# A change to a kernel

A Trainium2 kernel in raw Bass. Each change is traced through the code before it is run; then its result is given, and at the end why.

## The inputs

From the reference program:

~~~python
kernel_name = 'mk_flamingo_gated_d2_seqx_r8_f5a1db'
~~~

The reference program's inputs, by name, type and shape:

~~~text
x: float32 [2, 256, 512]
ctx_4096: float32 [2, 512, 512]
mask_SxS2_bk0: bool [256, 512]
g_xattn: float32 [2]
g_ffn: float32 [2]
L0_xattn_x1_scale: float32 [1]
L0_xattn_x1_zp: float32 [1]
L0_xattn_x2_scale: float32 [1]
L0_xattn_x2_zp: float32 [1]
L0_ffn_W_base: float32 [512, 512]
L0_ffn_b_base: float32 [512]
L0_ffn_enc0: float32 [32, 512]
L0_ffn_enc1: float32 [8, 512]
L0_ffn_coefs0: float32 [3, 512, 32]
L0_ffn_coefs1: float32 [3, 512, 8]
L0_ffn_mask0: bool [3, 512, 32]
L0_ffn_mask1: bool [3, 512, 8]
L1_xattn_w_q: float32 [512, 512]
L1_xattn_w_k: float32 [128, 512]
L1_xattn_w_v: float32 [128, 512]
L1_xattn_w_out: float32 [512, 512]
L1_ffn_w_gate: float32 [1376, 512]
L1_ffn_w_up: float32 [1376, 512]
L1_ffn_w_down: float32 [512, 1376]
~~~

## The kernel

This version passes the check below. Parts that the changes do not touch are left out, as marked.

~~~python
from contextlib import ExitStack
import numpy as np
import concourse.bass as bass
from concourse import mybir
P = 128
B, SQ, SK, D = 2, 256, 512, 512
NT = B * SQ // P
KT = D // P
NH, DH, NG = 32, 16, 8
HG = NH // NG
ST = SK // P
NTERM = 6
Q_TERMS = ((0, 1, 2), (3, 4), (5,))
NPICK = 2
KS = NTERM * DH
KM = KS + 3
FF = 1376
FT = -(-FF // P)
FCH = ((0, 512), (512, 512), (1024, FF - 1024))
NE, R0, R1 = 3, 32, 8
RR = R0 + R1
VW = 32
NCHUNK = NT * NG
NSC = NCHUNK // 4
ROUND = 12582912.0
HIDE = -(2.0 ** 127)
EPS = 1e-5
RSQRT_SEED = 520464379.0
ROOT_G = -0.5 / (2.0 / 3.0) ** 0.4
F32, BF16, I32, U8, U32 = (mybir.dt.float32, mybir.dt.bfloat16, mybir.dt.int32, mybir.dt.uint8, mybir.dt.uint32)
ALU = mybir.AluOpType
ACT = mybir.ActivationFunctionType
AX = mybir.AxisListType
LN_PARTS = 6
LAG_T = 11
LAG_PV = 25
PREPARATION = [
    ("scalars",), ("products",), ("warm", 0, 1, 60), ("xstats", 0), ("warm", 0, 4, 10), ("ln0", 0, 1), ("ln0", 0, 2), ("ln0", 0, 3),
    ("cquant", 0), ("ln0", 0, 4), ("ln0", 0, 5), ("ln0q", 0), ("adapters",), ("csum", 0), ("q1T", 0), ("r", 0),
    ("p", 0), ("ln1", 0, 0), ("ln1", 0, 1), ("ln1", 0, 2), ("ln1", 0, 3), ("xstats", 1), ("xstats", 2),
    ("xstats", 3), ("ln1", 0, 4), ("ln0", 1, 1), ("vt",), ("vones",), ("ln0", 1, 2), ("ln0", 1, 3),
    ("warm", 0, 0, 42), ("ln0", 1, 4), ("ln0", 1, 5), ("ln0q", 1), ("ln1", 0, 5), ("ln0r", 1), ("pick",),
    ("ln0", 2, 5), ("we",), ("k", 0, 0), ("k", 0, 1), ("k", 0, 2), ("mask",), ("ln0q", 2), ("bias", 0), ("q1T", 1),
    ("k", 0, 3), ("v", 1, 0), ("hT", 0, 1), ("k", 1, 0), ("y0", 0, 0), ("y0", 0, 1), ("ksplit", 0), ("r", 1),
    ("y0", 0, 2), ("y0", 0, 3), ("y0up", 0), ("fabs", 0, 0), ("k", 1, 1), ("ln2", 0, 0), ("k", 1, 2), ("ln2", 0, 1),
    ("v", 1, 1), ("fabs", 0, 1), ("ln2", 0, 2), ("k", 1, 3), ("ln2", 0, 3), ("fabs", 0, 2), ("fabs", 0, 3),
    ("ln2", 0, 4), ("p", 1), ("ln0r", 2), ("ln2", 0, 5), ("fsum", 0), ("fscale", 0),
    ("fround", 0, 0), ("fclamp", 0, 0), ("ln1", 1, 0), ("ln1", 1, 1), ("ln1", 1, 2), ("fround", 0, 1),
    ("fclamp", 0, 1), ("ln1", 1, 3), ("hT", 0, 2), ("warm", 0, 2, 10), ("ln1", 1, 4), ("fround", 0, 2),
    ("fternary", 0, 0), ("fternary", 0, 1), ("ln1", 1, 5), ("q", 0, 0), ("fclamp", 0, 2), ("q1T", 2), ("qsplit", 0),
    ("q", 0, 1), ("q", 0, 2), ("q", 0, 3), ("v", 0, 0), ("bias", 1), ("hT", 1, 1), ("v", 1, 2),
    ("v", 1, 3), ("fround", 0, 3), ("cquant", 1), ("y0", 1, 0), ("y0", 1, 1), ("y0", 1, 2), ("y0", 1, 3),
    ("y0up", 1), ("ln2", 1, 0), ("ln2", 1, 1), ("qpick", 0, 0), ("qpick", 0, 1), ("ln2", 1, 2), ("ln2", 1, 3),
    ("v", 0, 1), ("v", 0, 2), ("ln2", 1, 4), ("v", 0, 3), ("ln2", 1, 5), ("ksplit", 1), ("fclamp", 0, 3),
    ("hT", 1, 2), ("fternary", 0, 2), ("csum", 1), ("r", 2), ("p", 2),
]
FILL = {
    1: [("fternary", 0, 3)], 2: [("q", 1, 0)], 4: [("q", 1, 1)], 5: [("q", 1, 2), ("ln0", 3, 5)], 6: [("ln0q", 3)],
    9: [("vcopy", 0), ("vcopy", 1)], 10: [("q", 1, 3)], 11: [("ln0r", 3)], 12: [("ln1", 2, 0)],
    13: [("ln1", 2, 1), ("warm", 0, 3, 10)], 14: [("q1T", 3)], 16: [("r", 3)], 17: [("fload", 1)],
    19: [("ln1", 2, 2)], 24: [("ln1", 2, 3), ("ln1", 2, 4), ("qsplit", 1)], 25: [("ln1", 2, 5)],
    26: [("p", 3), ("fabs", 1, 0)], 27: [("bias", 2), ("fabs", 1, 1)], 28: [("hT", 2, 1), ("keepT",)],
    30: [("fabs", 1, 2), ("y0", 2, 0), ("y0", 2, 1), ("fabs", 1, 3), ("y0", 2, 2), ("y0", 2, 3)],
    32: [("y0up", 2), ("fsum", 1)], 38: [("fscale", 1), ("fround", 1, 0)],
# ... lines 65 to 68 left out
    49: [("ln1", 3, 1), ("aT", 0, 1), ("y1", 0, 0), ("ln1", 3, 2), ("y1", 0, 1)],
    50: [("fclamp", 1, 3), ("y1", 0, 2), ("fternary", 1, 3)], 51: [("ln1", 3, 3), ("y1", 0, 3), ("y1up", 0)],
    52: [("ln1", 3, 4)], 53: [("hT", 2, 2)], 54: [("q", 2, 0), ("q", 2, 1)], 55: [("q", 2, 2), ("fload", 2)],
    56: [("q", 2, 3), ("ln1", 3, 5), ("qsplit", 2)],
    58: [("fabs", 2, 0), ("ln3", 0, 0), ("bias", 3), ("ln3", 0, 1), ("ln3", 0, 2), ("hT", 3, 1)],
    59: [("ln3", 0, 3), ("ln3", 0, 4), ("ln3", 0, 5), ("ln3", 0, 6)],
    60: [("fabs", 2, 1), ("y0", 3, 0), ("fabs", 2, 2)], 61: [("y0", 3, 1)],
# ... lines 76 to 79 left out
    77: [("ffactors", 0), ("ln2", 3, 5)], 78: [("gu", 0, 1, 1), ("oT", 3)],
    80: [("hT", 3, 2), ("gu", 0, 2, 0), ("fclamp", 2, 0)], 81: [("fclamp", 2, 1), ("hidden", 0, 1)],
    82: [("q", 3, 0), ("q", 3, 1), ("fround", 2, 3), ("aT", 1, 0)], 83: [("aT", 1, 1)],
    84: [("y1", 1, 0), ("q", 3, 2), ("q", 3, 3), ("gu", 0, 2, 1), ("qsplit", 3), ("y1", 1, 1)],
    86: [("y1", 1, 2), ("y1", 1, 3), ("y1up", 1)], 89: [("hidden", 0, 2), ("ln3", 1, 0)],
    90: [("ln3", 1, 1), ("fternary", 2, 0)], 91: [("fclamp", 2, 2), ("fq", 0, 0), ("fq", 0, 1)], 94: [("oT", 4)],
    99: [("fclamp", 2, 3)], 104: [("fternary", 2, 1), ("fternary", 2, 2)], 105: [("fq", 0, 2), ("fq", 0, 3)],
# ... lines 87 to 109 left out
}
CLAMPED = (2,)
S_BANKS, T_BANKS = 3, 2
KEEP_FROM = 8
KEEP_ST = (0, 2)
def by_keep(c, s):
    return c >= KEEP_FROM and s in KEEP_ST
def blocks(t):
    return ((0, 4), (4, 8), (8, FT)) if t == NT - 1 else ((0, 8), (8, FT))
def schedule():
    s = list(PREPARATION)
    steps = 4 * NCHUNK
    for j in range(max(FILL) + 1):
        if 0 <= j < steps:
            s.append(("s", j))
        if 4 <= j < steps + 4:
            if j % 4 < 2:
                s.append(("maxsplit", j // 4 - 1, j % 4))
        if (j - LAG_T + 1) % 4 == 0 and 0 <= (j - LAG_T + 1) // 4 < NCHUNK:
            s.append(("m", (j - LAG_T + 1) // 4))
        if 0 <= j - LAG_T < steps:
            s.append(("t", (j - LAG_T) // 4, (j - LAG_T) % 4))
            if by_keep((j - LAG_T) // 4, (j - LAG_T) % 4):
# ... lines 133 to 142 left out
def drain_stage(use):
    kind = use[0]
    other = {"k": "ksplit", "q": "qsplit", "v": "vcopy", "y0": "y0up", "y1": "y1up", "y2": "y2up", "o": "oev"}
    if kind in other:
        return (other[kind],) + use[1:]
    return {"we": ("we",), "g": ("gu",) + use[1:] + (0,), "u": ("hidden",) + use[1:]}.get(kind, use)
def psum_uses(stages):
# ... lines 150 to 153 left out
    def take(use, now, banks):
        drained_at = at[drain_stage(use)]
        if now < at[("s", 0)] < drained_at:
            banks = late if drained_at < at[("t", 0, 0)] else late[T_BANKS:]
        i = min(banks, key=lambda b: busy_until[b])
        if busy_until[i] >= now and spare and banks is pool:
            i = min(spare, key=lambda b: busy_until[b])
        assert busy_until[i] < now or use[0] == "we", f"no bank is free for {use}"
        where[use] = (i, count[i])
        count[i] += 1
        busy_until[i] = at[drain_stage(use)]
    for now, stage in enumerate(stages):
        kind = stage[0]
# ... lines 167 to 170 left out
        elif kind == "t":
            spare = []
            take(stage, now, [S_BANKS + (ST * stage[1] + stage[2]) % T_BANKS])
        elif kind == "m":
            take(stage, now, pool)
        elif kind == "pv" and stage[2] == 0:
            take(("o", stage[1]), now, pool)
        elif kind == "tail":
# ... lines 179 to 184 left out
        elif kind in ("k", "v", "q", "y0", "y1", "y2"):
            if stage[2] == 0:
                take(stage[:2], now, pool)
        elif kind in ("warm", "vt", "csum", "q1T", "r", "p", "hT", "oT", "aT", "f1T", "f2T", "fscale", "qpick", "keepT"):
            take(stage, now, pool)
    return where
def gated_blocks_kernel(nc, x_in, ctx_in, ctxT_in, mask_in, scalars_in, wT_in, bias_in, enc_in, coef_in,
                        cmask_in, dft_in, wqT_in, wkvT_in, woT_in, wg_in, wu_in, wd_in, out):
    SCHEDULE = schedule()
    USE = psum_uses(SCHEDULE)
    ctx = ExitStack()
    with ctx:
        def sb(name, shape, dt):
            return ctx.enter_context(nc.sbuf_tensor(name, shape, dt))
        def sem(name):
            return ctx.enter_context(nc.semaphore(name))
        bank = [ctx.enter_context(nc.psum_tensor(f"bank{i}", [P, 512], F32)) for i in range(8)]
# ... lines 202 to 205 left out
        wT = sb("wT", [P, KT, D], F32)
        wqT = sb("wqT", [P, KT, D], F32)
        woT = sb("woT", [P, KT, D], F32)
        vp = sb("vp", [P, B * ST, NG, VW], F32)
        kst = sb("kst", [P, B, NG, SK], BF16)
        qst = sb("qst", [P, 2, NH, P], BF16)
        maskb = sb("maskb", [P, SQ // P, SK], BF16)
        ident_f = sb("ident_f", [P, P], F32)
        ident_b = sb("ident_b", [P, HG, P], BF16)
        ones_f = sb("ones_f", [P, P], F32)
        ones_b = sb("ones_b", [P, P], BF16)
        bias = sb("bias", [P, D], F32)
        tern = [sb(f"ternary{i}", [P, n], BF16) for i, n in enumerate((KT * FF, KT * FF, FT * D))]
        stage_w = sb("stage_w", [P, FT * D], F32)
        big = sb("big", [P, 4 * ST * 512], F32)
        ctx_n = big[:, 0:B * KT * D].rearrange("p (b k n) -> p b k n", b=B, k=KT)
        ctx_T = big[:, B * KT * D:2 * B * KT * D].rearrange("p (b k n) -> p b k n", b=B, k=KT)
        pt = big[:, :].rearrange("p (g s n) -> p g s n", g=4, s=ST)
        hid = sb("hid", [P, KT * D + 64], F32)
        dft = hid[:, 0:KT * D].rearrange("p (k n) -> p k n", k=KT)
# ... lines 226 to 229 left out
        wkvT = mixed[:, :].rearrange("p (w k n) -> p w k n", w=2, k=KT)
# ... lines 231 to 234 left out
        hT = sb("hT", [P, KT, P], F32)
# ... lines 236 to 239 left out
        q1, q1T = hq, hqT
# ... lines 241 to 249 left out
        minus = junk[0:KM - KS, 0:1, :]
        early = qst[:, 1, :, :].rearrange("p a b -> p (a b)").bitcast(F32)
        enc = early[:, 0:D]
        vt_sb = early[:, D:2 * D]
        coef = early[:, 2 * D:2 * D + KT * NE * RR].rearrange("p (k e r) -> p k e r", k=KT, e=NE)
        coef_rows = coef.rearrange("p k e r -> p k (e r)")
        cmask = early[:, 3 * D:3 * D + KT * NE * RR // 4].bitcast(U8).rearrange("p (k e r) -> p k e r", k=KT, e=NE)
        mask_u8 = early[:, 3 * D + P:3 * D + P + SQ // P * SK // 4].bitcast(U8).rearrange("p (a s) -> p a s", s=SK)
# ... lines 258 to 262 left out
        RS1, RS2, ZC1, ZC2, ALPHA, NAZ1, NAZ2, KZZ, WPROD, WDT, WOUT = range(11)
        rowt = sb("rowt", [P, 1], F32)
        unround = sb("unround", [P, 2], F32)
        mx = sb("mx", [P, 3, 3, HG], F32)
        mx_top = mx[:, :, :, :].rearrange("p c k h -> p (c k h)").bitcast(BF16).rearrange(
            "p (c k h two) -> p c k h two", c=3, k=3, two=2)[:, :, :, :, 1]
        rec = sb("rec", [P, HG, 4], F32)
        fs = sb("fs", [P, 2, 12], F32)
        wsum = sb("wsum", [P, 3, 4], F32)
# ... lines 272 to 274 left out
        q_dram = [nc.dram_tensor(f"q_parts{t}", (3, DH, NH * P), BF16, kind="Internal").ap() for t in range(NT)]
        k_dram = [nc.dram_tensor(f"k_parts{b}", (3, DH, NG * SK), BF16, kind="Internal").ap() for b in range(B)]
        ld_x = [sem(f"x_loaded{t}") for t in range(NT)]
        ld_scal, ld_dft, ld_coef, ld_wT, ld_wq, ld_wkv, ld_wo, ld_mask, ld_bias = (
            sem(n + "_loaded") for n in ("scalars", "dft", "coefs", "wT", "wq", "wkv", "wo", "mask", "bias"))
        ld_enc = sem("enc_loaded")
        enc_cleared = sem("enc_cleared")
        ld_ctx0 = [sem(f"ctx0_loaded{k}") for k in range(KT)]
        ld_ctx1 = sem("ctx1_loaded")
        ld_ctxT0 = [sem(f"ctxT0_loaded{k}") for k in range(KT)]
        ld_ctxT1 = sem("ctxT1_loaded")
        ld_ffn = [sem(f"ffn_loaded{w}") for w in range(3)]
        parts_stored = [sem(f"parts_stored{i}") for i in range(3)]
        k_stacked = [sem(f"k_stacked{b}") for b in range(B)]
        q_stacked = [sem(f"q_stacked{t}") for t in range(NT)]
        out_stored = sem("out_stored")
        consts_ready = sem("consts_ready")
        ones_ready = sem("ones_ready")
        vones_ready = sem("vones_ready")
        minus_ready = sem("minus_ready")
        kones_ready = sem("kones_ready")
# ... lines 296 to 318 left out
        part2_ready = sem("part2_ready")
        part3_ready = sem("part3_ready")
        max_halved = sem("max_halved")
        max_split = sem("max_split")
        pv_done = sem("pv_done")
        hq_ready = sem("hq_ready")
        gate_squared = sem("gate_squared")
        hid_q_ready = sem("hid_q_ready")
# ... lines 327 to 333 left out
        pool_step = sem("pool_step")
        def free_bank(pe, use):
            i, before = USE[use]
            if before:
                pe.wait_ge(drained[i], before)
            return bank[i]
        def bank_at(pe, use, k):
            return free_bank(pe, use) if k == 0 else bank[USE[use][0]]
        def fill(use):
            return filled[USE[use][0]]
        def drain(use):
            return drained[USE[use][0]]
        def wait_filled(eng, use):
            i, before = USE[use]
            eng.wait_ge(filled[i], before + 1)
            return bank[i]
        def wait_drained(eng, use):
            i, before = USE[use]
            eng.wait_ge(drained[i], before + 1)
        def tb(t):
            return t // (SQ // P), t % (SQ // P)
        WFF = ((wg_in, KT * FF), (wu_in, KT * FF), (wd_in, FT * D))
        def piece(w, i):
            n = WFF[w][1] // 4
            return slice(i * n, (i + 1) * n)
        HT_ORDER = [s for s in SCHEDULE if s[0] == "hT"]
        HT_READER = {s: (("y0", s[1]) if s[2] == 1 else ("q", s[1])) for s in HT_ORDER}
        LN_H = [s for s in SCHEDULE if s[0] in ("ln1", "ln2") and s[2] == LN_PARTS - 1]
        KEEPS = [s for s in SCHEDULE if s[0] == "keep"]
        SPLITS = [s for s in SCHEDULE if s[0] in ("ksplit", "qsplit")]
        block = ctx.enter_context(nc.Block())
        @block.sync
        def _(sp):
            sp.dma_start(x[:, 0, :], x_in[:, 0, :]).then_inc(ld_x[0], 16)
            for k in range(KT):
                sp.dma_start(ctx_n[:, 0, k], ctx_in[0, :, k]).then_inc(ld_ctx0[k], 16)
            sp.dma_start(wkvT, wkvT_in).then_inc(ld_wkv, 16)
            for k in range(KT):
                sp.dma_start(ctx_T[:, 0, k], ctxT_in[0, :, k]).then_inc(ld_ctxT0[k], 16)
            sp.dma_start(coef, coef_in).then_inc(ld_coef, 16)
            sp.dma_start(cmask, cmask_in).then_inc(ld_coef, 16)
            sp.dma_start(dft, dft_in).then_inc(ld_dft, 16)
            sp.wait_ge(enc_cleared, 1)
            for half in range(2):
                sp.dma_start(enc[64 * half:64 * half + RR, :], enc_in).then_inc(ld_enc, 16)
            sp.dma_start(wT[:, :, :], wT_in).then_inc(ld_wT, 16)
            sp.dma_start(bias[:, :], bias_in.partition_broadcast(P)).then_inc(ld_bias, 16)
            for t in range(1, NT):
                sp.dma_start(x[:, t, :], x_in[:, t, :]).then_inc(ld_x[t], 16)
            sp.dma_start(wqT[:, :, :], wqT_in).then_inc(ld_wq, 16)
            sp.dma_start(mask_u8, mask_in).then_inc(ld_mask, 16)
            sp.dma_start(ctx_T[:, 1], ctxT_in[1]).then_inc(ld_ctxT1, 16)
            sp.dma_start(ctx_n[:, 1], ctx_in[1]).then_inc(ld_ctx1, 16)
            sp.wait_ge(minus_ready, 1)
            for b in range(B):
                sp.dma_start(kst[KS:KM, b, :, :], minus.broadcast_to([KM - KS, NG, SK])).then_inc(kones_ready, 16)
            sp.dma_start(stage_w[:, 0:WFF[0][1]], WFF[0][0]).then_inc(ld_ffn[0], 16)
            sp.dma_start(woT[:, :, :], woT_in).then_inc(ld_wo, 16)
            for stage in SCHEDULE:
                kind = stage[0]
                if kind in ("ksplit", "qsplit"):
                    n, i = SPLITS.index(stage), stage[1]
                    dram, done = (k_dram[i], k_stacked[i]) if kind == "ksplit" else (q_dram[i], q_stacked[i])
                    for part in range(3):
                        if part == 0:
                            wait_drained(sp, (kind[0], i))
                        else:
                            sp.wait_ge((part2_ready, part3_ready)[part - 1], n + 1)
                        sp.dma_start(dram[part].rearrange("d (g n) -> g d n", g=NG),
                                     parts[:, part, :]).then_inc(parts_stored[part], 16)
                    if kind == "qsplit" and i >= 2:
                        wait_filled(sp, ("t", NG * (i - 2) + NG - 1, ST - 1))
                    if kind == "qsplit" and i == 1:
                        wait_filled(sp, ("we", KT - 1))
                        sp.wait_ge(mask_ready, SQ // P)
                    if kind == "ksplit":
                        for part in range(3):
                            sp.wait_ge(parts_stored[part], 16 * (n + 1))
                        for term, count in ((0, 3), (3, 2), (5, 1)):
                            sp.dma_start(kst[term * DH:(term + count) * DH, i, :, :],
                                         dram[0:count].rearrange("a d n -> (a d) n")).then_inc(done, 16)
                    else:
                        h0 = 0 if i else NPICK * HG
                        for part, terms in enumerate(Q_TERMS):
                            sp.wait_ge(parts_stored[part], 16 * (n + 1))
                            for term in terms:
                                sp.dma_start(qst[term * DH:(term + 1) * DH, i % 2, h0:NH, :],
                                             dram[part, :, h0 * P:NH * P]).then_inc(done, 16)
                elif kind == "y2up":
                    t = stage[1]
                    wait_drained(sp, ("y2", t))
                    sp.dma_start(out[t * P:(t + 1) * P, :], x[:, t, :]).then_inc(out_stored, 16)
            sp.wait_ge(out_stored, 16 * NT)
        @block.gpsimd
        def _(pool):
# ... lines 429 to 436 left out
            nc.gpsimd.affine_select(out=ident_f[:, :], in_=ident_f[:, :], compare_op=ALU.not_equal, fill=1.0, base=0,
                                    pattern=[[-1, P]], channel_multiplier=1).then_inc(pool_step, 1)
            pool.wait_ge(pool_step, 2)
            nc.gpsimd.tensor_copy(ident_b[:, 0, :], ident_f[:, :]).then_inc(consts_ready, 1)
            nc.gpsimd.tensor_copy(ident_b[:, 1, :], ident_f[:, :]).then_inc(consts_ready, 1)
            pool.wait_ge(consts_ready, 2)
            nc.gpsimd.tensor_copy(ident_b[:, 2:4, :].rearrange("p a b -> p (a b)").bitcast(U32),
                                  ident_b[:, 0:2, :].rearrange("p a b -> p (a b)").bitcast(U32)).then_inc(pool_step, 1)
            pool.wait_ge(pool_step, 3)
            for stage in SCHEDULE:
                kind = stage[0]
                if kind == "pick":
# ... lines 449 to 456 left out
                    for part in range(3):
                        for term in range(NTERM):
                            if term not in Q_TERMS[part]:
                                nc.gpsimd.memset(pick[:, :, part, term, :], 0.0).then_inc(pick_ready, 1)
                    pool.wait_ge(pick_ready, 2 * NTERM)
                elif kind == "vones":
                    nc.gpsimd.memset(vp[:, :, :, :], 0.0).then_inc(pool_step, 1)
                    pool.wait_ge(pool_step, 4)
                    nc.gpsimd.memset(vp[:, :, :, DH:DH + 1], 1.0).then_inc(vones_ready, 1)
                elif kind == "keep":
                    c, i = stage[1:]
# ... lines 468 to 519 left out
        def _(pe):
            mm, tr = nc.tensor.matmul, nc.tensor.transpose
            for stage in SCHEDULE:
                kind, t = stage[0], (stage[1] if len(stage) > 1 else 0)
                b, nt = tb(t)
                if kind == "warm":
                    pe.wait_ge(ones_ready, 2)
                    o = free_bank(pe, stage)
                    for n in range(stage[3]):
                        i = mm(o[:, 0:P], ones_b[:, :], ones_b[:, :], start=True, stop=True)
                        if n >= stage[3] - 2:
                            i.then_inc((fill(stage), drain(stage))[n - stage[3] + 2], 1)
                elif kind == "vt":
                    pe.wait_ge(adapters_ready, 1)
                    pe.wait_ge(ld_dft, 16)
                    o = free_bank(pe, stage)
                    for k in range(0, KT, 2):
                        for half in range(2):
                            i = mm(o[64 * half:64 * (half + 1), :], coef_rows[:, k + half, 0:64], dft[:, k + half, :], start=(k == 0),
                                   stop=(k == KT - 2))
                    i.then_inc(fill(stage), 1)
                elif kind == "we":
                    pe.wait_ge(ld_enc, 32)
# ... lines 543 to 614 left out
                elif kind == "k":
                    k = stage[2]
                    o = bank_at(pe, ("k", t), k)
                    if k == 0:
                        pe.wait_ge(ld_wkv, 16)
                    pe.wait_ge(ld_ctxT1 if t else ld_ctxT0[k], 16)
                    i = mm(o[:, :], wkvT[:, 0, k, :], ctx_T[:, t, k, :], start=(k == 0), stop=(k == KT - 1))
                    if k == KT - 1:
                        i.then_inc(fill(("k", t)), 1)
                elif kind == "v":
                    c = stage[2]
                    o = bank_at(pe, ("v", t), c)
                    if c == 0:
                        pe.wait_ge(ld_wkv, 16)
                    for k in range(KT):
                        if c == 0:
                            pe.wait_ge(ld_ctxT1 if t else ld_ctxT0[k], 16)
                        i = mm(o[:, c * P:(c + 1) * P], ctx_T[:, t, k, c * P:(c + 1) * P], wkvT[:, 1, k, :],
                               start=(k == 0), stop=(k == KT - 1))
                    if c == ST - 1:
# ... lines 635 to 639 left out
                elif kind == "s":
# ... lines 641 to 650 left out
                    o = free_bank(pe, stage)
                    mm(o[:, :], qst[0:KS, tile % 2, g * HG + hh, :], kst[0:KS, tb(tile)[0], g, :], start=True,
                       stop=True).then_inc(fill(stage), 1)
                elif kind == "m":
                    c = stage[1]
                    pe.wait_ge(max_split, c + 1)
                    o = free_bank(pe, stage)
                    for hh in range(HG):
                        i = mm(o[KS:KM, hh * P:(hh + 1) * P], mx_top[:, c % 3, :, hh], ident_b[:, 0, :], start=True, stop=True)
                    i.then_inc(fill(stage), 1)
                elif kind == "t":
                    c, s = stage[1:]
                    tile, g = c // NG, c % NG
                    b, nt = tb(tile)
                    if s == 0:
                        wait_drained(pe, ("m", c))
                        if c == 0:
                            pe.wait_ge(kones_ready, 16 * B)
                            pe.wait_ge(pool_step, 3)
                            pe.wait_ge(mask_ready, SQ // P)
                    o = free_bank(pe, stage)
                    i = mm(o[:, :], kst[0:KM, b, g, s * P:(s + 1) * P],
                           qst[0:KM, tile % 2, g * HG:(g + 1) * HG, :], start=True, stop=by_keep(c, s))
                    if not by_keep(c, s):
                        i = mm(o[:, :], maskb[:, nt, s * P:(s + 1) * P], ident_b[:, :, :], start=False, stop=True)
                    i.then_inc(fill(stage), 1)
                elif kind == "keepT":
                    pe.wait_ge(mask_ready, SQ // P)
# ... lines 679 to 760 left out
        def _(act):
# ... lines 762 to 765 left out
            for stage in SCHEDULE:
# ... lines 767 to 845 left out
                elif kind == "fternary" and stage[2] not in CLAMPED:
# ... lines 847 to 849 left out
                    act.wait_ge(unround_ready, 2)
                    fn(tern[w][:, piece(w, i)], stage_w[:, piece(w, i)], ACT.Tanh, scale=16.0,
                       bias=unround[:, 0:1]).then_inc(ternary_ready, 1)
                elif kind == "m":
                    c = stage[1]
                    o = wait_filled(act, stage)
                    fn(qst[KS:KM, c // NG % 2, c % NG * HG:(c % NG + 1) * HG, :],
                       o[KS:KM, :].rearrange("p (h n) -> p h n", h=HG), ACT.Copy).then_inc(drain(stage), 1)
                elif kind == "t":
                    c, s = stage[1:]
                    o = wait_filled(act, stage)
# ... lines 861 to 911 left out
        def _(dve):
            v = nc.vector
            steps, last = [0], {}
            def link(chain, i):
                steps[0] += 1
                last[chain] = steps[0]
                i.then_inc(dve_step, 1)
            def after(chain):
                dve.wait_ge(dve_step, last[chain])
# ... lines 921 to 955 left out
            def before(stage, kind):
                s = [a for a in SCHEDULE[:SCHEDULE.index(stage)] if a[0] == kind]
                return s[-1] if s else None
            link("hidden", v.memset(hid_qs[0][:, FF:FT * P], 0.0))
            after("hidden")
            for stage in SCHEDULE:
                kind, t = stage[0], (stage[1] if len(stage) > 1 else 0)
# ... lines 963 to 1009 left out
                        v.tensor_scalar(ctx_n[:, t, k, :], ctx_n[:, t, k, :], 255.0, ROUND, ALU.min,
                                        ALU.add).then_inc(ctx_rounded, 1)
                elif kind == "we":
                    dve.wait_ge(ld_wT, 16)
                    for k in range(KT):
                        o = wait_filled(dve, ("we", k))
                        v.tensor_tensor(wT[:, k, :], o[:, :], wT[:, k, :], ALU.add).then_inc(drain(("we", k)), 1)
                elif kind == "csum":
                    o = wait_filled(dve, stage)
# ... lines 1019 to 1074 left out
                elif kind == "s":
# ... lines 1076 to 1080 left out
                    elif j == 0:
                        dve.wait_ge(kones_ready, 16 * B)
                    if hh == 0 and c >= 3:
                        wait_filled(dve, ("m", c - 3))
                    v.tensor_tensor_reduce(junk[:, j % 2, :], o[:, :], maskb[:, tb(c // NG)[1], :], 1.0, HIDE, ALU.add, ALU.max,
                                           mx[:, c % 3, 0, hh:hh + 1]).then_inc(drain(stage), 1)
                elif kind == "oT":
                    sc = stage[1]
                    ov = wait_filled(dve, stage)[:, :].rearrange("p (h g s) -> p h g s", h=HG, g=4)
                    if sc >= 2:
                        wait_filled(dve, ("aT", sc // 2 - 1, sc % 2))
                    link("oT", v.reciprocal(rec[:, :, :], ov[:, :, :, DH]))
                    dst = attn[:, (sc % 2) * 256:(sc % 2 + 1) * 256].rearrange("p (g h d) -> p h g d", g=4, h=HG)
# ... lines 1094 to 1205 left out
def inverse_transform():
    j = np.arange(D)
    m = np.empty((D, D))
    m[0] = 1 / np.sqrt(D)
    for k in range(1, (D - 1) // 2 + 1):
        m[2 * k - 1] = np.sqrt(2 / D) * np.cos(2 * np.pi * k * j / D)
        m[2 * k] = np.sqrt(2 / D) * np.sin(2 * np.pi * k * j / D)
    m[D - 1] = (-1.0) ** j / np.sqrt(D)
    return (0.5 * m).astype(np.float32)
def rows_on_partitions(a):
    return a.reshape(-1, P, a.shape[-1]).transpose(1, 0, 2)
def kernel(**inputs):
# ... lines 1218 to 1223 left out
    coefs = np.concatenate([a["L0_ffn_coefs0"], a["L0_ffn_coefs1"]], axis=2)
# ... lines 1225 to 1247 left out
    t = {k: nc.dram_tensor(f"in_{k}", v.shape, mybir.dt.from_np(v.dtype), kind="ExternalInput").ap()
         for k, v in arrays.items()}
    out = nc.dram_tensor("out", (B * SQ, D), F32, kind="ExternalOutput").ap()
# ... lines 1251 to 1256 left out
~~~

## The check

Each version is built for the chip and then run in the instruction-level simulator with its race detector on. The run must end, and the outputs must be finite and agree with the reference within bounds. A version can fail by a data race, a semaphore race, a deadlock, NaN or inf, wrong values, a read of memory that it has not written, or a refusal by the build. The simulator fills memory that was never written with NaN and refuses most reads of bytes that still belong to an earlier tile.

## Change 1, to the kernel above

~~~diff
--- before.py
+++ after.py
@@ -27,38 +27,44 @@
 EPS = 1e-5
 RSQRT_SEED = 520464379.0
 ROOT_G = -0.5 / (2.0 / 3.0) ** 0.4
-F32, BF16, I32, U8, U32 = (mybir.dt.float32, mybir.dt.bfloat16, mybir.dt.int32, mybir.dt.uint8, mybir.dt.uint32)
+F32, BF16, I32, U8, U16 = (mybir.dt.float32, mybir.dt.bfloat16, mybir.dt.int32, mybir.dt.uint8, mybir.dt.uint16)
 ALU = mybir.AluOpType
 ACT = mybir.ActivationFunctionType
 AX = mybir.AxisListType
 LN_PARTS = 6
+LAG_M = 7
 LAG_T = 11
 LAG_PV = 25
 PREPARATION = [
+    ("load_x", 0), ("load_ctx", 0), ("load_ctx", 1), ("load_ctx", 2), ("load_ctx", 3), ("load_wkv",),
+    ("load_ctxT", 0), ("load_ctxT", 1), ("load_ctxT", 2), ("load_ctxT", 3), ("load_adapters",), ("load_dft", 0),
+    ("load_dft", 1), ("load_enc",), ("load_wT", 0), ("load_wT", 1), ("load_wT", 2), ("load_wT", 3), ("load_bias",),
+    ("load_x", 1), ("load_x", 2), ("load_x", 3), ("load_wq",), ("load_mask",), ("load_ctxT", 4), ("load_ctxT", 5),
+    ("load_ctxT", 6), ("load_ctxT", 7), ("load_ctx", 4), ("load_ones",), ("load_gate",), ("load_wo",),
     ("scalars",), ("products",), ("warm", 0, 1, 60), ("xstats", 0), ("warm", 0, 4, 10), ("ln0", 0, 1), ("ln0", 0, 2), ("ln0", 0, 3),
     ("cquant", 0), ("ln0", 0, 4), ("ln0", 0, 5), ("ln0q", 0), ("adapters",), ("csum", 0), ("q1T", 0), ("r", 0),
     ("p", 0), ("ln1", 0, 0), ("ln1", 0, 1), ("ln1", 0, 2), ("ln1", 0, 3), ("xstats", 1), ("xstats", 2),
     ("xstats", 3), ("ln1", 0, 4), ("ln0", 1, 1), ("vt",), ("vones",), ("ln0", 1, 2), ("ln0", 1, 3),
     ("warm", 0, 0, 42), ("ln0", 1, 4), ("ln0", 1, 5), ("ln0q", 1), ("ln1", 0, 5), ("ln0r", 1), ("pick",),
     ("ln0", 2, 5), ("we",), ("k", 0, 0), ("k", 0, 1), ("k", 0, 2), ("mask",), ("ln0q", 2), ("bias", 0), ("q1T", 1),
-    ("k", 0, 3), ("v", 1, 0), ("hT", 0, 1), ("k", 1, 0), ("y0", 0, 0), ("y0", 0, 1), ("ksplit", 0), ("r", 1),
+    ("k", 0, 3), ("v", 1, 0), ("hT", 0, 1), ("k", 1, 0), ("y0", 0, 0), ("y0", 0, 1), ("ksplit", 0), ("kstack", 0), ("r", 1),
     ("y0", 0, 2), ("y0", 0, 3), ("y0up", 0), ("fabs", 0, 0), ("k", 1, 1), ("ln2", 0, 0), ("k", 1, 2), ("ln2", 0, 1),
     ("v", 1, 1), ("fabs", 0, 1), ("ln2", 0, 2), ("k", 1, 3), ("ln2", 0, 3), ("fabs", 0, 2), ("fabs", 0, 3),
     ("ln2", 0, 4), ("p", 1), ("ln0r", 2), ("ln2", 0, 5), ("fsum", 0), ("fscale", 0),
     ("fround", 0, 0), ("fclamp", 0, 0), ("ln1", 1, 0), ("ln1", 1, 1), ("ln1", 1, 2), ("fround", 0, 1),
     ("fclamp", 0, 1), ("ln1", 1, 3), ("hT", 0, 2), ("warm", 0, 2, 10), ("ln1", 1, 4), ("fround", 0, 2),
-    ("fternary", 0, 0), ("fternary", 0, 1), ("ln1", 1, 5), ("q", 0, 0), ("fclamp", 0, 2), ("q1T", 2), ("qsplit", 0),
+    ("fternary", 0, 0), ("fternary", 0, 1), ("ln1", 1, 5), ("q", 0, 0), ("fclamp", 0, 2), ("q1T", 2), ("qsplit", 0), ("qstack", 0),
     ("q", 0, 1), ("q", 0, 2), ("q", 0, 3), ("v", 0, 0), ("bias", 1), ("hT", 1, 1), ("v", 1, 2),
     ("v", 1, 3), ("fround", 0, 3), ("cquant", 1), ("y0", 1, 0), ("y0", 1, 1), ("y0", 1, 2), ("y0", 1, 3),
     ("y0up", 1), ("ln2", 1, 0), ("ln2", 1, 1), ("qpick", 0, 0), ("qpick", 0, 1), ("ln2", 1, 2), ("ln2", 1, 3),
-    ("v", 0, 1), ("v", 0, 2), ("ln2", 1, 4), ("v", 0, 3), ("ln2", 1, 5), ("ksplit", 1), ("fclamp", 0, 3),
+    ("v", 0, 1), ("v", 0, 2), ("ln2", 1, 4), ("v", 0, 3), ("ln2", 1, 5), ("ksplit", 1), ("kstack", 1), ("fclamp", 0, 3),
     ("hT", 1, 2), ("fternary", 0, 2), ("csum", 1), ("r", 2), ("p", 2),
 ]
 FILL = {
     1: [("fternary", 0, 3)], 2: [("q", 1, 0)], 4: [("q", 1, 1)], 5: [("q", 1, 2), ("ln0", 3, 5)], 6: [("ln0q", 3)],
     9: [("vcopy", 0), ("vcopy", 1)], 10: [("q", 1, 3)], 11: [("ln0r", 3)], 12: [("ln1", 2, 0)],
     13: [("ln1", 2, 1), ("warm", 0, 3, 10)], 14: [("q1T", 3)], 16: [("r", 3)], 17: [("fload", 1)],
-    19: [("ln1", 2, 2)], 24: [("ln1", 2, 3), ("ln1", 2, 4), ("qsplit", 1)], 25: [("ln1", 2, 5)],
+    19: [("ln1", 2, 2)], 24: [("ln1", 2, 3), ("ln1", 2, 4), ("qsplit", 1), ("qstack", 1)], 25: [("ln1", 2, 5)],
     26: [("p", 3), ("fabs", 1, 0)], 27: [("bias", 2), ("fabs", 1, 1)], 28: [("hT", 2, 1), ("keepT",)],
     30: [("fabs", 1, 2), ("y0", 2, 0), ("y0", 2, 1), ("fabs", 1, 3), ("y0", 2, 2), ("y0", 2, 3)],
     32: [("y0up", 2), ("fsum", 1)], 38: [("fscale", 1), ("fround", 1, 0)],
@@ -69,7 +75,7 @@
     49: [("ln1", 3, 1), ("aT", 0, 1), ("y1", 0, 0), ("ln1", 3, 2), ("y1", 0, 1)],
     50: [("fclamp", 1, 3), ("y1", 0, 2), ("fternary", 1, 3)], 51: [("ln1", 3, 3), ("y1", 0, 3), ("y1up", 0)],
     52: [("ln1", 3, 4)], 53: [("hT", 2, 2)], 54: [("q", 2, 0), ("q", 2, 1)], 55: [("q", 2, 2), ("fload", 2)],
-    56: [("q", 2, 3), ("ln1", 3, 5), ("qsplit", 2)],
+    56: [("q", 2, 3), ("ln1", 3, 5), ("qsplit", 2), ("qstack", 2)],
     58: [("fabs", 2, 0), ("ln3", 0, 0), ("bias", 3), ("ln3", 0, 1), ("ln3", 0, 2), ("hT", 3, 1)],
     59: [("ln3", 0, 3), ("ln3", 0, 4), ("ln3", 0, 5), ("ln3", 0, 6)],
     60: [("fabs", 2, 1), ("y0", 3, 0), ("fabs", 2, 2)], 61: [("y0", 3, 1)],
@@ -80,7 +86,7 @@
     77: [("ffactors", 0), ("ln2", 3, 5)], 78: [("gu", 0, 1, 1), ("oT", 3)],
     80: [("hT", 3, 2), ("gu", 0, 2, 0), ("fclamp", 2, 0)], 81: [("fclamp", 2, 1), ("hidden", 0, 1)],
     82: [("q", 3, 0), ("q", 3, 1), ("fround", 2, 3), ("aT", 1, 0)], 83: [("aT", 1, 1)],
-    84: [("y1", 1, 0), ("q", 3, 2), ("q", 3, 3), ("gu", 0, 2, 1), ("qsplit", 3), ("y1", 1, 1)],
+    84: [("y1", 1, 0), ("q", 3, 2), ("q", 3, 3), ("gu", 0, 2, 1), ("qsplit", 3), ("qstack", 3), ("y1", 1, 1)],
     86: [("y1", 1, 2), ("y1", 1, 3), ("y1up", 1)], 89: [("hidden", 0, 2), ("ln3", 1, 0)],
     90: [("ln3", 1, 1), ("fternary", 2, 0)], 91: [("fclamp", 2, 2), ("fq", 0, 0), ("fq", 0, 1)], 94: [("oT", 4)],
     99: [("fclamp", 2, 3)], 104: [("fternary", 2, 1), ("fternary", 2, 2)], 105: [("fq", 0, 2), ("fq", 0, 3)],
@@ -110,6 +116,9 @@
 }
 CLAMPED = (2,)
 S_BANKS, T_BANKS = 3, 2
+MROWS = 3
+TQ = 32
+NQB = P // TQ
 KEEP_FROM = 8
 KEEP_ST = (0, 2)
 def by_keep(c, s):
@@ -125,8 +134,8 @@
         if 4 <= j < steps + 4:
             if j % 4 < 2:
                 s.append(("maxsplit", j // 4 - 1, j % 4))
-        if (j - LAG_T + 1) % 4 == 0 and 0 <= (j - LAG_T + 1) // 4 < NCHUNK:
-            s.append(("m", (j - LAG_T + 1) // 4))
+        if (j - LAG_M) % 4 == 0 and 0 <= (j - LAG_M) // 4 < NCHUNK:
+            s.append(("m", (j - LAG_M) // 4))
         if 0 <= j - LAG_T < steps:
             s.append(("t", (j - LAG_T) // 4, (j - LAG_T) % 4))
             if by_keep((j - LAG_T) // 4, (j - LAG_T) % 4):
@@ -171,8 +180,6 @@
         elif kind == "t":
             spare = []
             take(stage, now, [S_BANKS + (ST * stage[1] + stage[2]) % T_BANKS])
-        elif kind == "m":
-            take(stage, now, pool)
         elif kind == "pv" and stage[2] == 0:
             take(("o", stage[1]), now, pool)
         elif kind == "tail":
@@ -211,7 +218,7 @@
         qst = sb("qst", [P, 2, NH, P], BF16)
         maskb = sb("maskb", [P, SQ // P, SK], BF16)
         ident_f = sb("ident_f", [P, P], F32)
-        ident_b = sb("ident_b", [P, HG, P], BF16)
+        ident_b = sb("ident_b", [P, 1, P], BF16)
         ones_f = sb("ones_f", [P, P], F32)
         ones_b = sb("ones_b", [P, P], BF16)
         bias = sb("bias", [P, D], F32)
@@ -263,9 +270,11 @@
         RS1, RS2, ZC1, ZC2, ALPHA, NAZ1, NAZ2, KZZ, WPROD, WDT, WOUT = range(11)
         rowt = sb("rowt", [P, 1], F32)
         unround = sb("unround", [P, 2], F32)
-        mx = sb("mx", [P, 3, 3, HG], F32)
+        mx = sb("mx", [P, 3, 4, HG], F32)
+        mx_all = mx[:, :, :, :].rearrange("p c k h -> p (c k h)").bitcast(U16).rearrange("p (c n) -> p c n", c=3)
         mx_top = mx[:, :, :, :].rearrange("p c k h -> p (c k h)").bitcast(BF16).rearrange(
-            "p (c k h two) -> p c k h two", c=3, k=3, two=2)[:, :, :, :, 1]
+            "p (c k h two) -> p c k h two", c=3, k=4, two=2)[:, :, :, :, 1]
+        mturn = sb("mturn", [P, MROWS, TQ], U16)
         rec = sb("rec", [P, HG, 4], F32)
         fs = sb("fs", [P, 2, 12], F32)
         wsum = sb("wsum", [P, 3, 4], F32)
@@ -275,14 +284,15 @@
         q_dram = [nc.dram_tensor(f"q_parts{t}", (3, DH, NH * P), BF16, kind="Internal").ap() for t in range(NT)]
         k_dram = [nc.dram_tensor(f"k_parts{b}", (3, DH, NG * SK), BF16, kind="Internal").ap() for b in range(B)]
         ld_x = [sem(f"x_loaded{t}") for t in range(NT)]
-        ld_scal, ld_dft, ld_coef, ld_wT, ld_wq, ld_wkv, ld_wo, ld_mask, ld_bias = (
-            sem(n + "_loaded") for n in ("scalars", "dft", "coefs", "wT", "wq", "wkv", "wo", "mask", "bias"))
+        ld_scal, ld_coef, ld_wq, ld_wkv, ld_wo, ld_mask, ld_bias = (
+            sem(n + "_loaded") for n in ("scalars", "coefs", "wq", "wkv", "wo", "mask", "bias"))
         ld_enc = sem("enc_loaded")
+        ld_dft = [sem(f"dft_loaded{i}") for i in range(KT // 2)]
+        ld_wT = [sem(f"wT_loaded{k}") for k in range(KT)]
         enc_cleared = sem("enc_cleared")
         ld_ctx0 = [sem(f"ctx0_loaded{k}") for k in range(KT)]
         ld_ctx1 = sem("ctx1_loaded")
-        ld_ctxT0 = [sem(f"ctxT0_loaded{k}") for k in range(KT)]
-        ld_ctxT1 = sem("ctxT1_loaded")
+        ld_ctxT = [sem(f"ctxT_loaded{i}") for i in range(B * KT)]
         ld_ffn = [sem(f"ffn_loaded{w}") for w in range(3)]
         parts_stored = [sem(f"parts_stored{i}") for i in range(3)]
         k_stacked = [sem(f"k_stacked{b}") for b in range(B)]
@@ -319,7 +329,10 @@
         part2_ready = sem("part2_ready")
         part3_ready = sem("part3_ready")
         max_halved = sem("max_halved")
+        max_padded = sem("max_padded")
         max_split = sem("max_split")
+        max_turned = sem("max_turned")
+        max_placed = [sem(f"max_placed{i}") for i in range(MROWS)]
         pv_done = sem("pv_done")
         hq_ready = sem("hq_ready")
         gate_squared = sem("gate_squared")
@@ -364,36 +377,47 @@
         block = ctx.enter_context(nc.Block())
         @block.sync
         def _(sp):
-            sp.dma_start(x[:, 0, :], x_in[:, 0, :]).then_inc(ld_x[0], 16)
-            for k in range(KT):
-                sp.dma_start(ctx_n[:, 0, k], ctx_in[0, :, k]).then_inc(ld_ctx0[k], 16)
-            sp.dma_start(wkvT, wkvT_in).then_inc(ld_wkv, 16)
-            for k in range(KT):
-                sp.dma_start(ctx_T[:, 0, k], ctxT_in[0, :, k]).then_inc(ld_ctxT0[k], 16)
-            sp.dma_start(coef, coef_in).then_inc(ld_coef, 16)
-            sp.dma_start(cmask, cmask_in).then_inc(ld_coef, 16)
-            sp.dma_start(dft, dft_in).then_inc(ld_dft, 16)
-            sp.wait_ge(enc_cleared, 1)
-            for half in range(2):
-                sp.dma_start(enc[64 * half:64 * half + RR, :], enc_in).then_inc(ld_enc, 16)
-            sp.dma_start(wT[:, :, :], wT_in).then_inc(ld_wT, 16)
-            sp.dma_start(bias[:, :], bias_in.partition_broadcast(P)).then_inc(ld_bias, 16)
-            for t in range(1, NT):
-                sp.dma_start(x[:, t, :], x_in[:, t, :]).then_inc(ld_x[t], 16)
-            sp.dma_start(wqT[:, :, :], wqT_in).then_inc(ld_wq, 16)
-            sp.dma_start(mask_u8, mask_in).then_inc(ld_mask, 16)
-            sp.dma_start(ctx_T[:, 1], ctxT_in[1]).then_inc(ld_ctxT1, 16)
-            sp.dma_start(ctx_n[:, 1], ctx_in[1]).then_inc(ld_ctx1, 16)
-            sp.wait_ge(minus_ready, 1)
-            for b in range(B):
-                sp.dma_start(kst[KS:KM, b, :, :], minus.broadcast_to([KM - KS, NG, SK])).then_inc(kones_ready, 16)
-            sp.dma_start(stage_w[:, 0:WFF[0][1]], WFF[0][0]).then_inc(ld_ffn[0], 16)
-            sp.dma_start(woT[:, :, :], woT_in).then_inc(ld_wo, 16)
             for stage in SCHEDULE:
-                kind = stage[0]
-                if kind in ("ksplit", "qsplit"):
+                kind, i = stage[0], (stage[1] if len(stage) > 1 else 0)
+                if kind == "load_x":
+                    sp.dma_start(x[:, i, :], x_in[:, i, :]).then_inc(ld_x[i], 16)
+                elif kind == "load_ctx":
+                    if i < KT:
+                        sp.dma_start(ctx_n[:, 0, i], ctx_in[0, :, i]).then_inc(ld_ctx0[i], 16)
+                    else:
+                        sp.dma_start(ctx_n[:, 1], ctx_in[1]).then_inc(ld_ctx1, 16)
+                elif kind == "load_ctxT":
+                    sp.dma_start(ctx_T[:, i // KT, i % KT], ctxT_in[i // KT, :, i % KT]).then_inc(ld_ctxT[i], 16)
+                elif kind == "load_wkv":
+                    sp.dma_start(wkvT, wkvT_in).then_inc(ld_wkv, 16)
+                elif kind == "load_adapters":
+                    sp.dma_start(coef, coef_in).then_inc(ld_coef, 16)
+                    sp.dma_start(cmask, cmask_in).then_inc(ld_coef, 16)
+                elif kind == "load_dft":
+                    sp.dma_start(dft[:, 2 * i:2 * i + 2], dft_in[:, 2 * i:2 * i + 2]).then_inc(ld_dft[i], 16)
+                elif kind == "load_enc":
+                    sp.wait_ge(enc_cleared, 1)
+                    for half in range(2):
+                        sp.dma_start(enc[64 * half:64 * half + RR, :], enc_in).then_inc(ld_enc, 16)
+                elif kind == "load_wT":
+                    sp.dma_start(wT[:, i, :], wT_in[:, i]).then_inc(ld_wT[i], 16)
+                elif kind == "load_bias":
+                    sp.dma_start(bias[:, :], bias_in.partition_broadcast(P)).then_inc(ld_bias, 16)
+                elif kind == "load_wq":
+                    sp.dma_start(wqT[:, :, :], wqT_in).then_inc(ld_wq, 16)
+                elif kind == "load_mask":
+                    sp.dma_start(mask_u8, mask_in).then_inc(ld_mask, 16)
+                elif kind == "load_ones":
+                    sp.wait_ge(minus_ready, 1)
+                    for b in range(B):
+                        sp.dma_start(kst[KS:KM, b, :, :], minus.broadcast_to([KM - KS, NG, SK])).then_inc(kones_ready, 16)
+                elif kind == "load_gate":
+                    sp.dma_start(stage_w[:, 0:WFF[0][1]], WFF[0][0]).then_inc(ld_ffn[0], 16)
+                elif kind == "load_wo":
+                    sp.dma_start(woT[:, :, :], woT_in).then_inc(ld_wo, 16)
+                elif kind in ("ksplit", "qsplit"):
                     n, i = SPLITS.index(stage), stage[1]
-                    dram, done = (k_dram[i], k_stacked[i]) if kind == "ksplit" else (q_dram[i], q_stacked[i])
+                    dram = k_dram[i] if kind == "ksplit" else q_dram[i]
                     for part in range(3):
                         if part == 0:
                             wait_drained(sp, (kind[0], i))
@@ -401,12 +425,16 @@
                             sp.wait_ge((part2_ready, part3_ready)[part - 1], n + 1)
                         sp.dma_start(dram[part].rearrange("d (g n) -> g d n", g=NG),
                                      parts[:, part, :]).then_inc(parts_stored[part], 16)
-                    if kind == "qsplit" and i >= 2:
+                elif kind in ("kstack", "qstack"):
+                    i = stage[1]
+                    n = SPLITS.index((kind[0] + "split", i))
+                    dram, done = (k_dram[i], k_stacked[i]) if kind == "kstack" else (q_dram[i], q_stacked[i])
+                    if kind == "qstack" and i >= 2:
                         wait_filled(sp, ("t", NG * (i - 2) + NG - 1, ST - 1))
-                    if kind == "qsplit" and i == 1:
+                    if kind == "qstack" and i == 1:
                         wait_filled(sp, ("we", KT - 1))
                         sp.wait_ge(mask_ready, SQ // P)
-                    if kind == "ksplit":
+                    if kind == "kstack":
                         for part in range(3):
                             sp.wait_ge(parts_stored[part], 16 * (n + 1))
                         for term, count in ((0, 3), (3, 2), (5, 1)):
@@ -419,6 +447,12 @@
                             for term in terms:
                                 sp.dma_start(qst[term * DH:(term + 1) * DH, i % 2, h0:NH, :],
                                              dram[part, :, h0 * P:NH * P]).then_inc(done, 16)
+                elif kind == "m":
+                    c = stage[1]
+                    sp.wait_ge(max_turned, c + 1)
+                    for qb in range(NQB):
+                        sp.dma_start(qst[KS:KM, c // NG % 2, c % NG * HG:(c % NG + 1) * HG, qb * TQ:(qb + 1) * TQ],
+                                     mturn[qb * TQ + 1:qb * TQ + 1 + 2 * 3 * HG:2, c % MROWS, :].bitcast(BF16)).then_inc(max_placed[c % MROWS], 16)
                 elif kind == "y2up":
                     t = stage[1]
                     wait_drained(sp, ("y2", t))
@@ -438,11 +472,6 @@
                                     pattern=[[-1, P]], channel_multiplier=1).then_inc(pool_step, 1)
             pool.wait_ge(pool_step, 2)
             nc.gpsimd.tensor_copy(ident_b[:, 0, :], ident_f[:, :]).then_inc(consts_ready, 1)
-            nc.gpsimd.tensor_copy(ident_b[:, 1, :], ident_f[:, :]).then_inc(consts_ready, 1)
-            pool.wait_ge(consts_ready, 2)
-            nc.gpsimd.tensor_copy(ident_b[:, 2:4, :].rearrange("p a b -> p (a b)").bitcast(U32),
-                                  ident_b[:, 0:2, :].rearrange("p a b -> p (a b)").bitcast(U32)).then_inc(pool_step, 1)
-            pool.wait_ge(pool_step, 3)
             for stage in SCHEDULE:
                 kind = stage[0]
                 if kind == "pick":
@@ -461,7 +490,7 @@
                     pool.wait_ge(pick_ready, 2 * NTERM)
                 elif kind == "vones":
                     nc.gpsimd.memset(vp[:, :, :, :], 0.0).then_inc(pool_step, 1)
-                    pool.wait_ge(pool_step, 4)
+                    pool.wait_ge(pool_step, 3)
                     nc.gpsimd.memset(vp[:, :, :, DH:DH + 1], 1.0).then_inc(vones_ready, 1)
                 elif kind == "keep":
                     c, i = stage[1:]
@@ -531,9 +560,9 @@
                             i.then_inc((fill(stage), drain(stage))[n - stage[3] + 2], 1)
                 elif kind == "vt":
                     pe.wait_ge(adapters_ready, 1)
-                    pe.wait_ge(ld_dft, 16)
                     o = free_bank(pe, stage)
                     for k in range(0, KT, 2):
+                        pe.wait_ge(ld_dft[k // 2], 16)
                         for half in range(2):
                             i = mm(o[64 * half:64 * (half + 1), :], coef_rows[:, k + half, 0:64], dft[:, k + half, :], start=(k == 0),
                                    stop=(k == KT - 2))
@@ -617,7 +646,7 @@
                     o = bank_at(pe, ("k", t), k)
                     if k == 0:
                         pe.wait_ge(ld_wkv, 16)
-                    pe.wait_ge(ld_ctxT1 if t else ld_ctxT0[k], 16)
+                    pe.wait_ge(ld_ctxT[KT * t + k], 16)
                     i = mm(o[:, :], wkvT[:, 0, k, :], ctx_T[:, t, k, :], start=(k == 0), stop=(k == KT - 1))
                     if k == KT - 1:
                         i.then_inc(fill(("k", t)), 1)
@@ -628,7 +657,7 @@
                         pe.wait_ge(ld_wkv, 16)
                     for k in range(KT):
                         if c == 0:
-                            pe.wait_ge(ld_ctxT1 if t else ld_ctxT0[k], 16)
+                            pe.wait_ge(ld_ctxT[KT * t + k], 16)
                         i = mm(o[:, c * P:(c + 1) * P], ctx_T[:, t, k, c * P:(c + 1) * P], wkvT[:, 1, k, :],
                                start=(k == 0), stop=(k == KT - 1))
                     if c == ST - 1:
@@ -651,28 +680,20 @@
                     o = free_bank(pe, stage)
                     mm(o[:, :], qst[0:KS, tile % 2, g * HG + hh, :], kst[0:KS, tb(tile)[0], g, :], start=True,
                        stop=True).then_inc(fill(stage), 1)
-                elif kind == "m":
-                    c = stage[1]
-                    pe.wait_ge(max_split, c + 1)
-                    o = free_bank(pe, stage)
-                    for hh in range(HG):
-                        i = mm(o[KS:KM, hh * P:(hh + 1) * P], mx_top[:, c % 3, :, hh], ident_b[:, 0, :], start=True, stop=True)
-                    i.then_inc(fill(stage), 1)
                 elif kind == "t":
                     c, s = stage[1:]
                     tile, g = c // NG, c % NG
                     b, nt = tb(tile)
                     if s == 0:
-                        wait_drained(pe, ("m", c))
+                        pe.wait_ge(max_placed[c % MROWS], 16 * NQB * (c // MROWS + 1))
                         if c == 0:
                             pe.wait_ge(kones_ready, 16 * B)
-                            pe.wait_ge(pool_step, 3)
                             pe.wait_ge(mask_ready, SQ // P)
                     o = free_bank(pe, stage)
                     i = mm(o[:, :], kst[0:KM, b, g, s * P:(s + 1) * P],
                            qst[0:KM, tile % 2, g * HG:(g + 1) * HG, :], start=True, stop=by_keep(c, s))
                     if not by_keep(c, s):
-                        i = mm(o[:, :], maskb[:, nt, s * P:(s + 1) * P], ident_b[:, :, :], start=False, stop=True)
+                        i = mm(o[:, :], maskb[:, nt, s * P:(s + 1) * P], ident_b[:, 0:1, :].broadcast_to([P, HG, P]), start=False, stop=True)
                     i.then_inc(fill(stage), 1)
                 elif kind == "keepT":
                     pe.wait_ge(mask_ready, SQ // P)
@@ -850,11 +871,6 @@
                     act.wait_ge(unround_ready, 2)
                     fn(tern[w][:, piece(w, i)], stage_w[:, piece(w, i)], ACT.Tanh, scale=16.0,
                        bias=unround[:, 0:1]).then_inc(ternary_ready, 1)
-                elif kind == "m":
-                    c = stage[1]
-                    o = wait_filled(act, stage)
-                    fn(qst[KS:KM, c // NG % 2, c % NG * HG:(c % NG + 1) * HG, :],
-                       o[KS:KM, :].rearrange("p (h n) -> p h n", h=HG), ACT.Copy).then_inc(drain(stage), 1)
                 elif kind == "t":
                     c, s = stage[1:]
                     o = wait_filled(act, stage)
@@ -956,6 +972,8 @@
             def before(stage, kind):
                 s = [a for a in SCHEDULE[:SCHEDULE.index(stage)] if a[0] == kind]
                 return s[-1] if s else None
+            v.memset(mx[:, :, 3, :], 0.0).then_inc(max_padded, 1)
+            dve.wait_ge(max_padded, 1)
             link("hidden", v.memset(hid_qs[0][:, FF:FT * P], 0.0))
             after("hidden")
             for stage in SCHEDULE:
@@ -1010,8 +1028,8 @@
                         v.tensor_scalar(ctx_n[:, t, k, :], ctx_n[:, t, k, :], 255.0, ROUND, ALU.min,
                                         ALU.add).then_inc(ctx_rounded, 1)
                 elif kind == "we":
-                    dve.wait_ge(ld_wT, 16)
-                    for k in range(KT):
+                    for k in range(KT):
+                        dve.wait_ge(ld_wT[k], 16)
                         o = wait_filled(dve, ("we", k))
                         v.tensor_tensor(wT[:, k, :], o[:, :], wT[:, k, :], ALU.add).then_inc(drain(("we", k)), 1)
                 elif kind == "csum":
@@ -1081,12 +1099,20 @@
                     elif j == 0:
                         dve.wait_ge(kones_ready, 16 * B)
                     if hh == 0 and c >= 3:
-                        wait_filled(dve, ("m", c - 3))
+                        dve.wait_ge(max_turned, c - 2)
                     v.tensor_tensor_reduce(junk[:, j % 2, :], o[:, :], maskb[:, tb(c // NG)[1], :], 1.0, HIDE, ALU.add, ALU.max,
                                            mx[:, c % 3, 0, hh:hh + 1]).then_inc(drain(stage), 1)
+                elif kind == "m":
+                    c = stage[1]
+                    dve.wait_ge(max_split, c + 1)
+                    if c >= MROWS:
+                        dve.wait_ge(max_placed[c % MROWS], 16 * NQB * (c // MROWS))
+                    v.transpose(mturn[:, c % MROWS, :], mx_all[:, c % 3, :]).then_inc(max_turned, 1)
                 elif kind == "oT":
                     sc = stage[1]
                     ov = wait_filled(dve, stage)[:, :].rearrange("p (h g s) -> p h g s", h=HG, g=4)
+                    if sc:
+                        wait_drained(dve, ("oT", sc - 1))
                     if sc >= 2:
                         wait_filled(dve, ("aT", sc // 2 - 1, sc % 2))
                     link("oT", v.reciprocal(rec[:, :, :], ov[:, :, :, DH]))
~~~

### Trace

1. Hunks in order.
- Constants: `U32` becomes `U16`; `LAG_M = 7` is added.
- `PREPARATION` and `FILL` gain `load_*`, `kstack` and `qstack`. `MROWS = 3`, `TQ = 32` and `NQB = 4` are new.
- `schedule` moves `("m", c)` from step 4c+10 to 4c+7. `psum_uses` no longer takes a bank for `m`.
- `ident_b` shrinks to [P,1,P], `mx` grows to four rows of HG, and `mx_all` and `mturn` are new.
- `ld_dft`, `ld_wT` and `ld_ctxT` become lists. `max_padded`, `max_turned` and `max_placed[3]` are new.
- The SP stream becomes schedule-driven and places the maxima by DMA. Pool loses two copies, and `vones` waits for 3.
- PE loses stage `m`, waits on `max_placed`, and broadcasts the identity. ACT loses `m`.
- DVE gains a pad memset, a transpose, and an `oT` wait.

2. Loads: does each reader still have its wait? All `load_*` stages stand at the head of `PREPARATION`, in the old issue order. `load_ctxT` i=0 gives `ctx_T[:,0,0]`, i=5 gives `ctx_T[:,1,1]`, i=7 gives `ctx_T[:,1,3]`; the reader `pe.wait_ge(ld_ctxT[KT * t + k], 16)` uses the same index. `load_ctx` 4 takes the else branch for batch 1. `load_dft` 0 and 1 fill k=0..1 and k=2..3, and `vt` at k=0 and k=2 waits on `ld_dft[0]` and `ld_dft[1]`. `we` waits on `ld_wT[k]` before adding into row k. Each list semaphore belongs to one DMA, so 16 means landed. Hidden readers under old names cannot be seen.

3. Does SP block itself? `load_enc` waits on `enc_cleared` and `load_ones` on `minus_ready`, the same waits at the same positions among the loads as before. Each `kstack`/`qstack` directly follows its split, with `n = SPLITS.index((kind[0] + "split", i))`, the same count. `qstack` 2 at step 56 waits on t(7,3), issued at step 7·4+3+11 = 42; `qstack` 3 at 84 waits on t(15,3), at step 74. Both are earlier stages.

4. Does the transpose produce the layout the DMA expects? A chunk of `mx` is 4·4 fp32 = 32 uint16, so `mx_all[:, c % 3, :]` is [128,32], and `mturn[:, c % MROWS, :]` is [128,32]. The Trainium skill's VectorE page says DVE transposes independent 32×32 blocks, so row 32·qb+n, column q, holds element n of partition 32·qb+q. Element n is 2(4k+h)+two; the high half, which is the bf16, has n = 1,3,…,23 for k=0..2. The slice `qb*TQ+1 : qb*TQ+1+24 : 2` is 12 partitions in (k,h) order. The destination walks 3 rows, 4 heads, 32 queries: 384 elements on both sides, same order. The last block starts at 97 and ends at row 119, inside 128. The old matmul put `mx_top[:, c % 3, :, hh]` on row KS+k at column hh·P+q, which is the same placement. A uint16 below 2^24 survives fp32 conversion, so bits are kept.

5. Is the DMA operand legal? The source steps two rows in dim 0 and nothing across partitions later; the destination steps partitions in dim 0 only. Shapes [3,4,32] and [12,32] differ, yet `dram[part].rearrange("d (g n) -> g d n", g=NG)` against `parts[:, part, :]`, [8,16,512] against 128 rows, is likewise unequal and is accepted by the build. Dtypes agree after `.bitcast(BF16)`, so no cast is asked of HWDGE.

6. Are all 32 elements written before the transpose? Row k=3 comes from `v.memset(mx[:, :, 3, :], 0.0)` with the following `max_padded` wait, for all three slots. Row 0 comes from the reduction. Rows 1 and 2 are filled by `maxsplit`, whose body is left out; `max_split >= c+1` is the guard PE used. Whether the low halves of row 2 are written is not printed. They land on even rows of `mturn`, which no DMA reads.

7. Slot reuse in `mx`. s of chunk 3 waits `max_turned >= 1`, that is chunk 0 transposed; chunk 31 waits 29, chunk 28 transposed, slot 31%3 = 1 = 28%3. m(c-3) stands at step 4c-5, before s at 4c, on the same DVE stream, so no cycle arises. The later `maxsplit` rows follow s of that chunk.

8. Slot reuse in `mturn` and the counts. Each chunk adds 4·16 = 64 to `max_placed[c % 3]`. c=0: PE wants 64. c=3: DVE wants 64 before overwriting, PE wants 128. c=31: DVE wants 640, PE 704; slot 1 holds c=1,…,31, eleven chunks, 704. Can a partial set of one chunk plus early completions of the next meet a wait, the hazard the skill's DMA page warns of? The DMAs of c+3 wait on `max_turned >= c+4`, which follows the DVE wait for the full 64 multiple. No mixture exists.

9. Is the `qst` destination free? m(16) rewrites rows 96–98 of half 0, read by t(0). SP waits `max_turned >= 17`; that follows the reductions of s(16), whose matmuls follow t(0) on PE, and the skill's TensorE page has matmuls complete in program order. m(8) writes over `early`; s(8) needs the stacked q of tile 1, and `qstack` 1 waited on `we` and `mask_ready`. The s guard itself is in left-out lines. Rows 0–95 of `qstack` are disjoint from 96–98.

10. The removed Pool copies. `pool_step` was 1, 2, 3, then 4 at `vones`; now `vones` reaches 3 and waits for 3. PE's removed `pool_step` 3 wait guarded heads 1–3 of `ident_b`, which no longer exist. Head 0 increments `consts_ready`; the old PE stage `m` read that head with no wait of its own, so PE had met it earlier. A hidden wait for `consts_ready` 2 would hang, but only the removed Pool copy visibly needed it. The broadcast moving operand has zero step over HG and 512 columns, within the limit.

11. Waits lost with `m`. DVE's `wait_filled(dve, ("m", c - 3))` also carried PE progress; the s fills carry later progress. ACT's next t fill follows PE's `max_placed` wait, so ACT still trails the maxima. Could `rec` be rewritten while the last `oT` still reads it? The new `wait_drained(dve, ("oT", sc - 1))` points to an earlier stage. Dropping a bank user only frees pool slots; waits follow `USE`.

12. Could DVE and SP lock each other? DVE m(c) waits on SP m(c-3), whose only inputs are earlier schedule stages. The new waits on `max_split`, `max_turned` and `max_placed` all point to the same or an earlier stage in `SCHEDULE`. Space falls: `ident_b` loses 768 bytes, `mturn` adds 192, `mx` 48.

13. Weighing: no fault emerges in printed lines. The riskiest access is the placement DMA into `qst` from `mturn`, closed by `pe.wait_ge(max_placed[c % MROWS], 16 * NQB * (c // MROWS + 1))` and DVE's matching wait. Residual risk lies in left-out waits on `consts_ready` and orderings that hung on `m`. The forecast is a pass.

Verdict before the run: it passes the check (chance of passing: 77 in 100).

### Result

The version passed the check.

## Why change 1 passed

A near version produced NaN or inf:

~~~text
NonfiniteError: mx has 2 nan elements, 0.048828125%
~~~

From that version to this one:

~~~diff
--- before.py
+++ after.py
@@ -28,5 +28,5 @@
 RSQRT_SEED = 520464379.0
 ROOT_G = -0.5 / (2.0 / 3.0) ** 0.4
-F32, BF16, I32, U8, U32 = (mybir.dt.float32, mybir.dt.bfloat16, mybir.dt.int32, mybir.dt.uint8, mybir.dt.uint32)
+F32, BF16, I32, U8, U16 = (mybir.dt.float32, mybir.dt.bfloat16, mybir.dt.int32, mybir.dt.uint8, mybir.dt.uint16)
 ALU = mybir.AluOpType
 ACT = mybir.ActivationFunctionType
@@ -272,8 +272,8 @@
         unround = sb("unround", [P, 2], F32)
         mx = sb("mx", [P, 3, 4, HG], F32)
-        mx_all = mx[:, :, :, :].rearrange("p c k h -> p (c k h)").bitcast(BF16).rearrange("p (c n) -> p c n", c=3)
+        mx_all = mx[:, :, :, :].rearrange("p c k h -> p (c k h)").bitcast(U16).rearrange("p (c n) -> p c n", c=3)
         mx_top = mx[:, :, :, :].rearrange("p c k h -> p (c k h)").bitcast(BF16).rearrange(
             "p (c k h two) -> p c k h two", c=3, k=4, two=2)[:, :, :, :, 1]
-        mturn = sb("mturn", [P, MROWS, TQ], BF16)
+        mturn = sb("mturn", [P, MROWS, TQ], U16)
         rec = sb("rec", [P, HG, 4], F32)
         fs = sb("fs", [P, 2, 12], F32)
@@ -453,5 +453,5 @@
                     for qb in range(NQB):
                         sp.dma_start(qst[KS:KM, c // NG % 2, c % NG * HG:(c % NG + 1) * HG, qb * TQ:(qb + 1) * TQ],
-                                     mturn[qb * TQ + 1:qb * TQ + 1 + 2 * 3 * HG:2, c % MROWS, :]).then_inc(max_placed[c % MROWS], 16)
+                                     mturn[qb * TQ + 1:qb * TQ + 1 + 2 * 3 * HG:2, c % MROWS, :].bitcast(BF16)).then_inc(max_placed[c % MROWS], 16)
                 elif kind == "y2up":
                     t = stage[1]
~~~

The place most easily broken is the element type of the turned block. `mx_all` takes whole fp32 maxima as 16-bit halves. The upper half is the bf16 that is wanted; the lower half holds raw mantissa bits, and as bf16 some such patterns are NaN.

The near version had `.bitcast(BF16)` in `mx_all` and BF16 in `mturn`. Its run stopped with "mx has 2 nan elements, 0.048828125%". 2/4096 is that percentage, and 128 × 32 = 4096 is one chunk's slice `mx_all[:, c % 3, :]`, so the operand is likely that of `v.transpose`; the message names only `mx`. Neither half is a wrong sum: the low halves were only misread as floats.

Here `.bitcast(U16)` makes them integers, which have no NaN, and integers below 2^24 come through VectorE exactly (the Trainium skill, VectorE). `.bitcast(BF16)` returns only on the DMA source, whose slice `qb * TQ + 1:...:2` picks the odd rows, the upper halves. The old `m` also read only those, through `mx_top`, which protected it.

The deciding rule, a float operand with NaN that `v.transpose` reads is refused, comes from the message. Reuse is held by `max_turned` and the 64 counts per chunk on `max_placed`.

On a chip. No chip run of this version is shown, and a pass in the simulator leaves that open.

The trace in hindsight. The forecast was right. Step 4 decided it: layout, odd rows 97 to 119 for the last block, and uint16 bits kept. The near version's danger, low halves that read as NaN under a bf16 view, was never named; step 6 only asked whether they were written and noted that no DMA reads their rows.

The pass settles for the simulator the doubts on `consts_ready` and on the unequal DMA shapes of step 5. It shows that row 2's low halves do no harm. Step 6 (`maxsplit`), step 9 (the guard of `s`) and step 10 ("PE had met it earlier") rested on left-out lines.

To carry over. When a transpose or copy carries fp32 words as 16-bit halves, check the low halves under the view's dtype: as bf16 they can be NaN, so move them as uint16 and view as bf16 only the halves that are real bf16.
